# A change to a kernel

A Trainium2 kernel in raw Bass. Each change is traced through the code before it is run; then its result is given, and at the end why.

## The inputs

The reference program's inputs, by name, type and shape:

~~~text
x: float32 [2, 512, 128]
cond_256: float32 [2, 32]
L0_cond_rms_w: float32 [128]
L0_cond_wg_W: float32 [128, 8]
L0_cond_wg_b: float32 [8]
L0_cond_gg_W: float32 [32, 8]
L0_cond_gg_b: float32 [8]
L0_cond_W1: float32 [8, 128, 256]
L0_cond_b1: float32 [8, 256]
L0_cond_W2: float32 [8, 256, 256]
L0_cond_b2: float32 [8, 256]
L0_cond_W3: float32 [8, 256, 128]
L0_cond_b3: float32 [8, 128]
L0_ffn_q_w: float32 [128, 128]
L0_ffn_q_b: float32 [128]
L0_ffn_k_w: float32 [128, 64]
L0_ffn_k_b: float32 [64]
L0_ffn_v_w: float32 [128, 64]
L0_ffn_v_b: float32 [64]
L0_ffn_o_w: float32 [128, 128]
L0_ffn_o_b: float32 [128]
L0_ffn_router_w: float32 [128, 8]
L0_ffn_router_b: float32 [8]
L0_ffn_w1: float32 [8, 128, 256]
L0_ffn_b1: float32 [8, 256]
L0_ffn_w2: float32 [8, 256, 128]
L0_ffn_b2: float32 [8, 128]
L1_cond_Wqkv: float32 [384, 128]
L1_cond_bqkv: float32 [384]
L1_cond_Wout: float32 [128, 128]
L1_cond_bout: float32 [128]
L1_cond_Wc1: float32 [128, 160]
L1_cond_bc1: float32 [128]
L1_cond_Wc2: float32 [16, 128]
L1_cond_bc2: float32 [16]
L1_cond_We1: float32 [128, 32]
L1_cond_be1: float32 [128]
L1_cond_We2: float32 [128, 128]
L1_cond_be2: float32 [128]
L1_cond_ln_g: float32 [128]
L1_cond_ln_b: float32 [128]
L1_ffn_router_w: float32 [16, 128]
L1_ffn_router_b: float32 [16]
L1_ffn_w1: float32 [16, 128, 512]
L1_ffn_b1: float32 [16, 512]
L1_ffn_w2: float32 [16, 512, 128]
L1_ffn_b2: float32 [16, 128]
~~~

## The kernel

This version passes the check below. Parts that the changes do not touch are left out, as marked.

~~~python
import concourse.bass as bass
from concourse import mybir
from contextlib import ExitStack
P = 128
B, S, D = 2, 512, 128
TPB = S // P
NT = B * TPB
EA, MA = 8, 256
EB, MB = 8, 256
EC, MC = 16, 512
CAP = 160
WA = 4 * MA + 4
GA = ((1, 4), (4, 8))
NTA = tuple(2 * (b - a) + EA - 1 for a, b in GA)
S0 = EA + 3
S1 = S0 + NTA[0]
# ... lines 17 to 22 left out
H = 16
HPG = 4
NG = H // HPG
SL = 32
VW = 16
HD = (4, 8)
# ... lines 29 to 41 left out
def places(fields):
    at, out = 0, {}
# ... lines 44 to 49 left out
def build(nc, x_tok_d, xT_d, early_d, late_d, sel_d, wa_d, wb_d, wc_d, out_d):
# ... lines 51 to 53 left out
    with ctx:
        def sb(name, shape, dt=F32):
            return ctx.enter_context(nc.sbuf_tensor(name, shape, dt))
        def sem(name):
            return ctx.enter_context(nc.semaphore(name))
        packed_d = nc.dram_tensor("packed_rows", [NSLOT, ROW], F32, kind="Internal").ap()
# ... lines 60 to 65 stand in the diff
            f32_at = {name: once.enter_context(nc.sbuf_tensor(name, [P, n], F32)) for name, n in REGIONS}
        f32r_at = {name: sb(name + "_r", [P, n], F32R) for name, n in REGIONS}
        x_tok = sb("x_tok", [P, NT, D])
        xT_yT = f32_at["xT_yT"][:, :].rearrange("p (k s) -> p k s", k=2)
        xT, yT = xT_yT[:, 0, :], xT_yT[:, 1, :]
# ... lines 71 to 77 stand in the diff
        wc = [wa[:, e, 0:2 * MC] if e < EC // 2 else wc_late[:, e - EC // 2, :] for e in range(EC)]
        ident_r = sb("ident_r", [P, P], F32R)
        wgs = sb("wgs", [P, EA])
# ... lines 81 to 100 left out
        OT, aoT, tT = work[:, 3072:3584], work[:, 3584:4096], work[:, 4096:4608]
# ... lines 102 to 110 left out
        qH = sb("qH", [P, S], F32R)
        qL = sb("qL", [P, S], F32R)
        kH = sb("kH", [P, S], F32R)
        kL = sb("kL", [P, S], F32R)
        NV = B * TPB * H * VW
        v_c = sb("v_c", [P, NV + S])
# ... lines 117 to 123 stand in the diff
        rank = Ks[:, 0, 128:160].rearrange("p (t e) -> p t e", t=TPB)
        picked = Ks[:, 0, 160:224].rearrange("p (k t e) -> p k t e", k=2, t=TPB)
        ends, expert_f = Ks[0:1, 0, 224:232], Ks[0:1, 0, 232:248]
        past = Ks[0:1, 0, 256:384].rearrange("p (i e) -> p i e", e=EA)
        Qs = sb("Qs", [P, 3, S], F32R)
        Qm = sb("Qm", [P, 2, S], F32R)
# ... lines 130 to 151 left out
        coh = sb("coh", [P, TPB, H])
# ... lines 153 to 177 left out
        full = {s: sem("full_" + s) for s in SLOTS}
        taken = {s: sem("taken_" + s) for s in SLOTS}
# ... lines 180 to 182 left out
        x_in, xT_in, early_in, late_in, sel_in = (sem(n) for n in ("x_in", "xT_in", "early_in", "late_in", "sel_in"))
        wa_in = [sem(f"wa_in{e}") for e in range(EA)]
        wb_in = sem("wb_in")
        wc_in = [sem(f"wc_in{q}") for q in range(4)]
        consts_r, consts_b = sem("ident_r_ready"), sem("bf16_consts")
        zero_ready, pool_clear, clear0 = sem("zero_ready"), sem("pool_clear"), sem("cleared")
        ssq_done, var_done, sd_done = sem("ssq_done"), sem("var_done"), sem("sd_done")
        gate_w_ready = sem("gate_w_ready")
        shifted, expd, cw_ready = sem("logits_shifted"), sem("logits_expd"), sem("cw_ready")
        dve_chain = sem("dve_chain")
        oha_ready, put_a_ready, ring_set = sem("oha_ready"), sem("put_a_ready"), sem("ring_set")
# ... lines 194 to 206 stand in the diff
        put_ready, back_ready, pack_ready = sem("put_ready"), sem("back_ready"), sem("rows_to_pack")
        ZEROED = 16 * (NST // 4 + NPAIR // P // 4)
        zeroed, putted, pk_in = sem("packed_zeroed"), sem("rows_put"), [sem(f"packed_in{q}") for q in range(NST // 4)]
        eo_out, got_in = sem("results_out"), [sem(f"results_in{c}") for c in range(NT // 2)]
        out_ready, out_done = sem("out_ready"), sem("out_done")
# ... lines 212 to 214 left out
        def la(name):
            a, b = LATE_AT[name]
            return late[:, a:b]
        ident = ea("ident")
        filled_at = {}
        def wait_full(eng, key):
            s, n = filled_at[key]
            eng.wait_ge(full[s], n)
            return ps(s)
        def wait_taken(eng, key):
            s, n = filled_at[key]
            eng.wait_ge(taken[s], n)
        NAB = B * EA
        NGB = B * NG
        STEPS = NGB * TPB
        def maxima_at(i, place):
# ... lines 231 to 244 stand in the diff
            out += {NG * TPB + 5: [("aoT", 0)], NG * TPB + 6: [("proj", 0)],
# ... lines 246 to 257 stand in the diff
            early_jobs[1][at] = [half] + early_jobs[1].get(at, [])
        a_jobs = {(1, 0): [("count_a", 0)], (3, 2): [("count_a", 1)], (5, 2): [("gates_a",)],
                  (S0 - 2, 1): [("xp", 0, 0)], (S0 + 1, 1): [("xp", 0, 1)], (S0 + 5, 1): [("xp", 0, 2)],
                  (S0 + 9, 1): [("xp", 0, 3)], (S1 - 3, 0): [("xp", 1, 0)], (S1 + 1, 1): [("xp", 1, 1)],
                  (S1 + 5, 1): [("xp", 1, 2)], (S1 + 9, 1): [("xp", 1, 3)],
                  (12, 2): [("weightsT_a", 0)], (13, 2): [("bias_a", 0)], (14, 2): [("weightsT_a", 1)],
                  (15, 2): [("bias_a", 1)], (13, 0): [("field", 0)], (15, 0): [("field", 1)], (17, 0): [("field_sd",)],
                  (18, 0): [("field_fp",)], (20, 0): [("field", 2)], (22, 0): [("field", 3)], (22, 2): [("field_exp",)],
# ... lines 266 to 275 stand in the diff
                  "field_norm", "dense_a", "sum_a")
        def live(n):
# ... lines 278 to 291 left out
        ROWS, EO_ROWS = 4 * P, 2 * P
# ... lines 293 to 307 left out
        def _(pe):
            fills = {s: 0 for s in SLOTS}
            mm = nc.tensor.matmul
            def claim(key, s):
                if fills[s]:
                    pe.wait_ge(taken[s], fills[s])
                fills[s] += 1
                filled_at[key] = (s, fills[s])
                return ps(s)
            def filled(last, key):
                last.then_inc(full[filled_at[key][0]], 1)
# ... lines 319 to 349 left out
            def attention(L):
                hd = HD[L]
                src = c0 if L == 0 else x1
                def cT_(b):
                    if L:
                        wait_taken(pe, ("b2", (b + 1) * EB - 1))
                    else:
                        pe.wait_ge(c0_ready, b + 1)
                    transposes((L, "cT", b), "mi", [src[:, b * TPB + t, :] for t in range(TPB)])
                def qk(b, i):
                    wait_taken(pe, (L, "cT", b))
                    w = la("wqk0") if L == 0 else la(("wq1", "wk1")[i])
                    filled(mm(claim((L, "qk", b, i), "mi"), w, cT, start=True, stop=True), (L, "qk", b, i))
                def v(b):
                    wait_taken(pe, (L, "cT", b))
# ... lines 365 to 369 left out
                def tanh(b):
                    filled(mm(claim(("tanh", b), "mi"), la("wc1x"), cT, start=True, stop=True), ("tanh", b))
                def coh_(b):
                    wait_taken(pe, ("tanh", b))
                    p = claim(("coh", b), "mi")
                    for t in range(TPB):
                        last = mm(p[:, t * H:(t + 1) * H], tT[:, t * P:(t + 1) * P], la("wc2"), start=True, stop=True)
                    filled(last, ("coh", b))
                def vsum_(b):
                    wait_taken(pe, (L, "v", b))
                    p = claim(("vsum", b), "mi")
# ... lines 381 to 407 stand in the diff
                               (L, "max", G, qt, j))
                def place_maxima(G):
                    pe.wait_ge(MP_ready, L * NGB + G + 1)
                    p = claim((L, "mT", G), "mi")
                    for qt in range(TPB):
                        last = mm(p[:, qt * P:(qt + 1) * P], MP[:, qt, :, :].rearrange("p j s -> p (j s)"), ident_r[:, :],
                                  start=True, stop=True)
                    filled(last, (L, "mT", G))
                def scores(i, jp):
                    G, kt = divmod(i, TPB)
# ... lines 418 to 425 left out
                def values(i):
                    G, kt = divmod(i, TPB)
# ... lines 428 to 431 left out
                    p = ps("pv")
# ... lines 433 to 438 left out
                    if kt < TPB - 1:
                        last.then_inc(pv_read, 1)
                    else:
                        filled(last, (L, "pv", G))
                def turn(G):
                    wait_taken(pe, (L, "pv", G))
                    transposes((L, "o", G), "mi", [OT[:, q * P:(q + 1) * P] for q in range(TPB)])
                def aoT_(b):
                    key = (L, "aoT", b)
# ... lines 448 to 451 left out
                    wait_taken(pe, (L, "o", (b + 1) * NG - 1))
# ... lines 453 to 456 left out
                def proj(b):
                    wait_taken(pe, (L, "aoT", b))
# ... lines 459 to 467 left out
                def logits(b):
# ... lines 469 to 477 left out
                def count(b):
                    pe.wait_ge(ohb_ready, b + 1)
                    pe.wait_ge(consts_b, 2)
                    p = claim(("count", b), "mi")
                    for t in range(TPB):
                        T = b * TPB + t
                        for u in range(T + 1):
                            last = mm(p[:, t * EC:(t + 1) * EC], before_b[:, :] if u == T else ones_b[:, :],
# ... lines 486 to 498 stand in the diff
                         "maxT": place_maxima, "aoT": aoT_, "proj": proj}[name](*at)
                def main():
# ... lines 501 to 580 left out
            def bias(kind, b, rows):
# ... lines 582 to 586 left out
            def first_of(L, n, place, free):
                for name, *at in early_jobs[L].get((n, place), []):
                    if name == "max":
                        at.append(("m1" if free % 2 else "m0", "pv"))
                    second["job"](name, *at)
            pe.wait_ge(gate_w_ready, 1)
            p = claim("gl", "m0")
            for t in range(NT):
                last = mm(p[:, t * EA:(t + 1) * EA], xT[:, t * P:(t + 1) * P], wgs[:, :], start=True, stop=True)
# ... lines 596 to 601 stand in the diff
                        {"count_a": count_a, "xp": xp, "field": field, "weightsT_a": lambda b: weightsT("a", b),
                         "bias_a": lambda b: bias("a", b, ea("b3a"))}[name](*at)
                else:
                    first["job"](name, *at, *([("m1", "pv")] if name == "max" else []))
# ... lines 606 to 661 left out
                transposes((kind, q), ("pv", "mi")[n % 2], [src[tiles * q + i] for i in range(tiles)])
# ... lines 663 to 696 left out
        def _(act):
            A = nc.scalar.activation
            def field(step):
                if step == 0:
                    p = wait_full(act, "field0")
                    A(rT[:, :], p[:, 0:B], ACT.Relu, bias=la("be1")).then_inc(field_rT, 1)
                    A(bc1c[:, :], p[:, B:2 * B], ACT.Identity, bias=la("bc1")).then_inc(taken["mi"], 1)
            def field_sd_():
                act.wait_ge(field_var, 1)
                A(fsd[:, 1:2], fsd[:, 0:1], ACT.Sqrt).then_inc(field_sd, 1)
            def field_exp_():
                act.wait_ge(field_mx, 1)
                p = wait_full(act, "field3")
                A(fe[:, :], p[0:B, :], ACT.Exp, bias=fsd[:, 2:3], accum_out=fsd[:, 3:4]).then_inc(taken["mi"], 1)
# ... lines 711 to 715 left out
            A(rstd[:, :], ssq[:, :], ACT.Sqrt).then_inc(sd_done, 1)
            def a_h1(n):
# ... lines 718 to 722 left out
                last.then_inc(taken[filled_at["a1", n][0]], 1)
            def a_h2(n):
# ... lines 725 to 730 left out
                last.then_inc(taken[filled_at["a2", n][0]], 1)
            def a_out(n):
                p = wait_full(act, ("a3", n))[:, 0:P]
                if n < EA:
                    A(y_dense[:, n, :], p, ACT.Copy).then_inc(taken["m0"], 1)
                else:
# ... lines 737 to 739 left out
                    A(y_a[:, s % YRING, :], p, ACT.Copy).then_inc(taken["m0"], 1)
            def gates_a():
                act.wait_ge(shifted, 1)
                A(pr[:, :, 0:EA], lg[:, :, 0:EA], ACT.Exp).then_inc(expd, 1)
            def xp(g, q):
                p = wait_full(act, ("xp", g, q))
                n, a = min(4 * q + 4, NTA[g]) - 4 * q, xp_at(g, 4 * q)
                A(xpT[:, a:a + n, :].rearrange("p i s -> p (i s)"), p[:, 0:n * P], ACT.Copy).then_inc(taken["mi"], 1)
            def attention(L):
                def cT_(b):
                    p = wait_full(act, (L, "cT", b))
# ... lines 751 to 756 stand in the diff
                    p = wait_full(act, ("tanh", b))
                    A(tT, p, ACT.Tanh, bias=bc1c[:, b:b + 1]).then_inc(taken["mi"], 1)
# ... lines 759 to 781 stand in the diff
                        Gu, ku = divmod(i - 2, TPB)
                        act.wait_ge(pv_read, (L * NGB + Gu) * (TPB - 1) + ku + 1)
                    p = wait_full(act, (L, "s", i, jp))
                    A(E4[:, 2 * (i % 2) + jp, :, :], p, ACT.Exp, scale=float(HD[L]) ** -0.5).then_inc(taken[f"s{jp}"], 1)
                def take_values(G):
                    p = wait_full(act, (L, "pv", G))
                    A(OT, p, ACT.Copy).then_inc(taken["pv"], 1)
                def aoT_(b):
                    p = wait_full(act, (L, "aoT", b))
                    A(aoT, p, ACT.Copy).then_inc(taken[filled_at[(L, "aoT", b)][0]], 1)
                def proj(b):
                    if L == 0:
                        p = wait_full(act, ("mla", b))
                        A(mlaT[:, b * S:(b + 1) * S], p, ACT.Identity, bias=la("bo0")).then_inc(taken["mi"], 1)
                    else:
                        p = wait_full(act, ("yT", b))
                        A(yT[:, b * S:(b + 1) * S], p, ACT.Identity, bias=la("bout_col")).then_inc(taken["mi"], 1)
                def logits(b):
                    if L == 0:
                        act.wait_ge(shifted, 1 + b + 1)
                        T = slice(b * TPB, (b + 1) * TPB)
                        A(pr[:, T, 0:EB], lg[:, T, 0:EB], ACT.Exp).then_inc(expd, 1)
                def count(b):
                    act.wait_ge(gdiff, b + 1)
# ... lines 806 to 816 stand in the diff
                        exps(i, 1)
                        for k in jobs(L, i, 0):
# ... lines 819 to 880 left out
            def c_h1(e):
# ... lines 882 to 884 left out
                for c in range(FC):
                    o = LATE_AT["b1c"][0] + FC * e + c
                    last = A(hC[:, e % 2, c, :], p[:, c // 2, (c % 2) * CAP:(c % 2 + 1) * CAP], ACT.Gelu,
                             bias=late[:, o:o + 1])
                last.then_inc(taken[f"s{e % 2}"], 1)
            for kind, k in c_steps:
                if kind == "h1":
                    c_h1(k)
                elif kind != "out" and k % 2:
# ... lines 894 to 897 left out
                    to = pkT[:, k * ROWS:(k + 1) * ROWS] if kind == "pk" else \
                        eo_tok[:, 2 * k:2 * k + 2, :].rearrange("p t d -> p (t d)")
                    A(to, p, ACT.Copy).then_inc(taken[filled_at[(kind, k)][0]], 1)
        @block.vector
        def _(dve):
# ... lines 903 to 933 left out
            V.tensor_copy(before_b[:, :], ea("before")).then_inc(consts_b, 1)
# ... lines 935 to 939 left out
            pv = p[:, 0:B * EA].rearrange("p (b e) -> p b e", b=B)
# ... lines 941 to 949 left out
            pv = p[:, 0:NT * EA].rearrange("p (t e) -> p t e", e=EA)
            V.tensor_tensor(lg[:, :, 0:EA], pv, wide(rstd[:, :], EA), ALU.mult).then_inc(taken["m0"], 1)
# ... lines 952 to 1008 left out
            def sum_a(g, part):
                a, b = GA[g]
                dve.wait_ge(y_got[g], 16 * 2 * (b - a))
# ... lines 1012 to 1020 left out
                else:
                    last.then_inc(c0_ready, 1)
# ... lines 1023 to 1046 left out
            def combine(kind, n, acc):
                b, e = divmod(n, 8)
                key = ("b2", n)
# ... lines 1050 to 1061 left out
                V.tensor_copy(cwT[:, :], p[0:EA, :]).then_inc(taken["mi"], 1)
            def bias(kind, b, acc):
# ... lines 1064 to 1066 left out
                    V.tensor_copy(a, p).then_inc(taken[filled_at[(kind, "bias", b)][0]], 1)
                else:
                    dve.wait_ge(x_cond_set, 1)
                    V.tensor_tensor(a, a, p, ALU.add).then_inc(taken[filled_at[(kind, "bias", b)][0]], 1)
# ... lines 1071 to 1081 left out
                    V.tensor_copy(fpT[:, :], p[:, 0:B]).then_inc(taken["mi"], 1)
# ... lines 1083 to 1095 left out
            def attention(L):
                hd = HD[L]
                def qk(b, i):
                    p = wait_full(dve, (L, "qk", b, i))
                    dve.wait_ge(H_done, (b + 1) if L == 0 else B + 2 * b + i + 1)
                    hi, lo = (kH, kL) if i else (qH, qL)
                    bias = la("bqk0" if L == 0 else ("bq1", "bk1")[i])
                    V.scalar_tensor_tensor(lo[:, :], p, bias, hi[:, :], ALU.add, ALU.subtract).then_inc(taken["mi"], 1)
                def v(b):
                    p = wait_full(dve, (L, "v", b))
                    if L == 0 and b == 0:
                        dve.wait_ge(clear0, 1)
# ... lines 1108 to 1112 left out
                def coh_(b):
                    p = wait_full(dve, ("coh", b))
                    V.tensor_tensor(coh2[:, b, :, :], p[:, 0:TPB * H].rearrange("p (t h) -> p t h", h=H),
                                    la("bc2").unsqueeze(1).to_broadcast([P, TPB, H]), ALU.add).then_inc(taken["mi"], 1)
# ... lines 1117 to 1124 left out
                def maxima(m, half):
                    G, qt = divmod(m, TPB)
                    if G >= NGB:
                        return
                    for j in (2 * half, 2 * half + 1):
                        key = (L, "max", G, qt, j)
                        p = wait_full(dve, key)
                        V.reduce_max(mx[:, G % 2, qt, j:j + 1], p, AX.X).then_inc(taken[filled_at[key][0]], 1)
                def place(G):
                    if L == 0 and G == 0:
                        dve.wait_ge(clear0, 1)
# ... lines 1136 to 1138 left out
                    V.tensor_tensor(MP[:, :, :, 1], mx[:, G % 2, :, :], MP[:, :, :, 0], ALU.subtract).then_inc(MP_ready, 1)
                def put_maxima(G):
                    p = wait_full(dve, (L, "mT", G))
                    V.tensor_tensor(Qm[:, G % 2, :], p, Qs[:, G % 3, :], ALU.add).then_inc(taken["mi"], 1)
# ... lines 1143 to 1156 left out
                def y_(b):
                    p = wait_full(dve, ("y", b))
                    V.tensor_tensor(y[:, b * TPB:(b + 1) * TPB, :], p.rearrange("p (t d) -> p t d", t=TPB),
                                    la("bout").unsqueeze(1).to_broadcast([P, TPB, D]), ALU.add).then_inc(
                        taken[filled_at[("y", b)][0]], 1)
                def logits(b):
# ... lines 1163 to 1165 left out
                    p = wait_full(dve, (L, "logits", b))
                    V.tensor_tensor(lg[:, T, 0:n], p[:, 0:TPB * n].rearrange("p (t e) -> p t e", e=n),
                                    la(rb).unsqueeze(1).to_broadcast([P, TPB, n]), ALU.add).then_inc(taken["mi"], 1)
                    wait_taken(dve, (L, "logits", b))
# ... lines 1170 to 1184 left out
                def count(b):
                    T = slice(b * TPB, (b + 1) * TPB)
                    p = wait_full(dve, ("count", b))[:, 0:TPB * EC].rearrange("p (t e) -> p t e", e=EC)
                    V.tensor_tensor(lg[:, T, :], oh[:, 0, T, :], p, ALU.mult)
                    V.tensor_tensor(pr[:, T, :], oh[:, 1, T, :], p, ALU.mult).then_inc(taken["mi"], 1)
                    wait_taken(dve, ("count", b))
# ... lines 1191 to 1220 left out
                def main():
                    for i in range(STEPS):
                        G, kt = divmod(i, TPB)
# ... lines 1224 to 1270 left out
            for kind, k in c_steps:
# ... lines 1272 to 1279 left out
                if kind in ("pk", "eo") and k % 2 == 0:
# ... lines 1281 to 1284 left out
                    to = pkT[:, k * ROWS:(k + 1) * ROWS] if kind == "pk" else \
                        eo_tok[:, 2 * k:2 * k + 2, :].rearrange("p t d -> p (t d)")
                    V.tensor_copy(to, p).then_inc(taken[filled_at[(kind, k)][0]], 1)
# ... lines 1288 to 1297 left out
        def _(sp):
            sp.dma_start(early[:, :], early_d).then_inc(early_in, 16)
            sp.dma_start(x_tok[:, :, :], x_tok_d).then_inc(x_in, 16)
            sp.dma_start(xT[:, :], xT_d).then_inc(xT_in, 16)
            def clear_rows(g):
                n = NTA[g] * D
                sp.dma_start(x_put_d[g].rearrange("(p t) d -> p (t d)", p=P),
                             Kp[:, :, :, :].rearrange("p a j s -> p (a j s)")[:, 0:n].bitcast(F32)).then_inc(x_clear[g], 16)
            for e in range(EA):
                sp.dma_start(wa[:, e, :], wa_d[:, e, :]).then_inc(wa_in[e], 16)
                if e == 3:
                    sp.wait_ge(keys_clear, 1)
                    clear_rows(0)
            clear_rows(1)
            def rows_in(g):
                sp.wait_ge(x_put[g], 16 * 2 * (GA[g][1] - GA[g][0]))
# ... lines 1314 to 1318 left out
            def clear_packed(q):
                sp.dma_start(packed_d.rearrange("(t p) c -> p t c", p=P)[:, 4 * q:4 * q + 4, :],
                             blank[:, 0:ROW].unsqueeze(1).to_broadcast([P, 4, ROW])).then_inc(zeroed, 16)
            def clear_pairs(q):
                sp.dma_start(pair_d.rearrange("(r p) d -> p r d", p=P)[:, 4 * q:4 * q + 4, :],
# ... lines 1324 to 1329 stand in the diff
                for i in range(NTA[g]):
                    n = (S0, S1)[g] + i
                    wait_taken(sp, ("a3", n))
                    sp.dma_start(y_put_d[g][i * P:(i + 1) * P, :], y_a[:, (n - S0) % YRING, :]
                                 ).then_inc(y_out[(n - S0) % YRING], 16)
# ... lines 1335 to 1340 stand in the diff
            sp.wait_ge(zero_ready, 3)
            results(0)
            results(1)
# ... lines 1344 to 1349 stand in the diff
            sp.wait_ge(putted, 16 * 2 * NT)
            for q in range(NQ):
                sp.dma_start(pk_tok[:, 4 * q:4 * q + 4, :],
                             packed_d.rearrange("(t p) c -> p t c", p=P)[:, 4 * q:4 * q + 4, :]).then_inc(pk_in[q], 16)
            sp.wait_ge(eo_out, 16 * NST)
# ... lines 1355 to 1358 left out
            for c in range(NT // 2):
                sp.wait_ge(out_ready, c + 1)
                sp.dma_start(out_d[:, 2 * c:2 * c + 2, :], x1[:, 2 * c:2 * c + 2, :]).then_inc(out_done, 16)
            sp.wait_ge(out_done, 16 * NT // 2)
        @block.gpsimd
        def _(pool):
            blank = ao[:, :, :].rearrange("p t d -> p (t d)")
            nc.gpsimd.memset(blank[:, 0:D], 0.0).then_inc(zero_ready, 1)
# ... lines 1367 to 1372 stand in the diff
            nc.gpsimd.memset(vaug[:, :, :, :, HD[0]:HD[0] + 1], 1.0).then_inc(clear0, 1)
            pool.wait_ge(x_in, 16)
            for g in range(2):
                pool.wait_ge(x_clear[g], 16)
                pool.wait_ge(put_a_ready, g + 1)
                for t in range(*GA[g]):
                    for k in range(2):
                        pool.indirect_dma_start(out=x_put_d[g],
# ... lines 1381 to 1387 stand in the diff
                if g:
                    pool.wait_ge(c0_ready, 1)
                for t in range(*GA[g]):
                    for k in range(2):
# ... lines 1392 to 1407 stand in the diff
            for e in range(EB):
                nc.gpsimd.tensor_copy(wb_high[e], wb[:, e, 0:MB]).then_inc(wb_high_set, 1)
# ... lines 1410 to 1412 left out
            def part_mla(b):
                m = slice(b * S, (b + 1) * S)
                wait_taken(pool, ("mla", b))
                nc.gpsimd.tensor_copy(mla_high[:, m], mlaT[:, m]).then_inc(mla_high_set, 1)
# ... lines 1417 to 1426 stand in the diff
                wait_taken(pool, ("b2", n))
# ... lines 1428 to 1434 stand in the diff
                nc.gpsimd.tensor_copy(to_pack[:, 1, T, 0:D], y[:, T, :]).then_inc(pack_ready, 1)
                pool.wait_ge(put_ready, b + 1)
                pool.wait_ge(pack_ready, b + 2)
# ... lines 1438 to 1451 left out
def kernel(**inputs):
# ... lines 1453 to 1456 left out
    f4 = np.float32
    def rows(m):
# ... lines 1459 to 1483 left out
    minus = np.zeros((P, 1), f4)
    for j in range(HPG):
        minus[SL * j:SL * j + 2] = -1.0
    late = {
# ... lines 1488 to 1497 left out
        "pe": np.sin(s_[:, None] / inv[None, :]).T,
        "wout": a["L1_cond_Wout"].T, "bout_col": cols(a["L1_cond_bout"]), "bout": rep(a["L1_cond_bout"]),
        "rc_w": a["L1_ffn_router_w"].T, "rc_b": rep(a["L1_ffn_router_b"]),
        "b1c": cols(a["L1_ffn_b1"]), "b2c": cols(a["L1_ffn_b2"]),
        "ones": np.ones((P, P), f4), "minus": minus,
# ... lines 1503 to 1520 stand in the diff
    arrays = {
# ... lines 1522 to 1528 stand in the diff
        "wc": np.concatenate([chunks(a[f"L1_ffn_w{i}"]) for i in (1, 2)], 2),
    }
    arrays = {k + "_dram": np.ascontiguousarray(v) for k, v in arrays.items()}
    nc = bacc.Bacc("TRN2", target_bir_lowering=False, num_devices=1)
    args = [nc.dram_tensor(k, v.shape, mybir.dt.from_np(v.dtype), kind="ExternalInput").ap() for k, v in arrays.items()]
# ... lines 1534 to 1538 left out
~~~

## The check

Each version is built for the chip and then run in the instruction-level simulator with its race detector on. The run must end, and the outputs must be finite and agree with the reference within bounds. A version can fail by a data race, a semaphore race, a deadlock, NaN or inf, wrong values, a read of memory that it has not written, or a refusal by the build. The simulator fills memory that was never written with NaN and refuses most reads of bytes that still belong to an earlier tile. The race detector takes semaphore waits and drains, with what follows from them, as order. Queue order serves between TensorE's matmuls and transposes, except in the row-tile case below; on another engine it does not order a compute instruction's write after an earlier compute instruction's read, whatever the distance. It also counts as data races, when nothing orders them, two engines on one PSUM bank and 32-partition quadrant, reads included; two matmuls from different row tiles of one tiling mode into one bank and quadrant; and two Pool instructions in which different Q7 cores both read or both write the same 16 partitions, the cores being counted from each operand's start partition. A wait on an engine's compute instruction covers its earlier compute instructions. Most reads of SBUF or PSUM bytes last written under another tensor's name are refused, padding included.

## Change 1, to the kernel above

~~~diff
--- before.py
+++ after.py
@@ -60,6 +60,8 @@
         x_put_d, y_put_d = ([nc.dram_tensor(f"{kind}_pairs{g}", [NTA[g] * P, D], F32, kind="Internal").ap()
                              for g in range(2)] for kind in ("x", "y"))
         pair_d = nc.dram_tensor("result_pairs", [NPAIR, D], F32, kind="Internal").ap()
+        parts_d = [[[nc.dram_tensor(f"{kind}_parts{L}{b}", [H, 3, HD[L], S], F32R, kind="Internal").ap() for kind in "qk"]
+                    for b in range(B)] for L in range(2)]
         REGIONS = (("xT_yT", 2 * B * S), ("wa", EA * WA), ("wb", EB * 2 * MB), ("wc_late", EC // 2 * 2 * MC),
                    ("work", 4608))
         with ExitStack() as once:
@@ -71,7 +73,7 @@
         mlaT = xT
         early = sb("early", [P, EARLY_N])
         late = sb("late", [P, LATE_N])
-        sel = sb("sel", [P, NG, 4, P], F32R)
+        sel = sb("sel", [P, 4, P], F32R)
         wa = f32_at["wa"][:, :].rearrange("p (e n) -> p e n", e=EA)
         wb = f32_at["wb"][:, :].rearrange("p (e n) -> p e n", e=EB)
         wc_late = f32_at["wc_late"][:, :].rearrange("p (e n) -> p e n", e=EC // 2)
@@ -117,7 +119,7 @@
         vaug = v_c[:, 0:NV].rearrange("p (b t h v) -> p b t h v", b=B, t=TPB, h=H)
         cT = v_c[:, NV:NV + S]
         Kp = sb("Kp", [P, 3, HPG, S], F32R)
-        Ks = sb("Ks", [P, 2, S])
+        Ks = sb("Ks", [P, 1, S])
         over = Ks[:, 0, 0:32].rearrange("p (e t) -> p e t", e=EA)
         tiles_of, first_at = Ks[:, 0, 32:40], Ks[:, 0, 40:48]
         below = Ks[:, 0, 64:128].rearrange("p (e f) -> p e f", e=EA)
@@ -194,13 +196,14 @@
         x_put, y_got = ([sem(f"{n}{g}") for g in range(2)] for n in ("x_rows_put", "y_rows_got"))
         xp_in = [[sem(f"xp_in{g}_{q}") for q in range(TPB)] for g in range(2)]
         y_out = [sem(f"y_rows_out{r}") for r in range(YRING)]
-        c0_ready, keys_clear = sem("c0_ready"), sem("keys_clear")
+        c0_ready, keys_clear, keys_set = sem("c0_ready"), sem("keys_clear"), sem("keys_set")
         x_clear = [sem(f"x_rows_clear{g}") for g in range(2)]
         wb_high_set, wb_split = sem("wb_high_set"), sem("wb_split")
         mla_high_set, mla_split = sem("mla_high_set"), sem("mla_split")
         field_rT, field_var, field_sd, field_fp = sem("field_rT"), sem("field_var"), sem("field_sd"), sem("field_fp")
         field_mx, field_exp = sem("field_mx"), sem("field_exp")
-        H_done, Kp_set, MP_ready, pv_read = sem("high_parts"), sem("Kp_set"), sem("maxima_placed"), sem("exps_used")
+        H_done, MP_ready, pv_read = sem("high_parts"), sem("maxima_placed"), sem("exps_used")
+        parts_out, stacks_in = sem("parts_out"), [sem(f"stacks_in{i}") for i in range(3)]
         coh_e, x_cond_set = sem("coh_expd"), sem("x_plus_cond")
         ohb_ready = sem("ohb_ready")
         gdiff, gexp = sem("gate_difference"), sem("gate_exp")
@@ -231,14 +234,15 @@
             n = 3 if i in (TPB - 1, TPB) else 2
             first = 2 * (i + TPB + 1) + (0 if i < TPB else 1 if i == TPB else 2)
             return [divmod(h, 2) for h in (range(first, first + 1) if place == 0 else range(first + 1, first + n))]
-        KEYS = NGB - 3
+        PARTS_OUT, STACK_IN = 16 * 6, 16 * 2 * HPG
+        def stack_loads(L, G):
+            n = sum(1 for l in range(L + 1) for g in range(1 - l, NGB if l < L else G + 1) if g % 3 == G % 3)
+            return STACK_IN * n
         def jobs(L, i, place):
             G, kt = divmod(i, TPB)
-            more = G + 2 < NGB
             if place == 0:
-                return [("sum_a", 1, 0)] * (L == 0 and i == 4) + {0: [("stackK2", G + 2)] * (more and G > 0), 1: [("stackQ", G + 2)] * more,
-                        2: [("turn", G - 1)] * (G > 0),
-                        3: [("maxT", G + 1)] * (G + 1 < NGB)}[kt]
+                return [("sum_a", 1, 0)] * (L == 0 and i == 4) + {2: [("turn", G - 1)] * (G > 0),
+                                                                  3: [("maxT", G + 1)] * (G + 1 < NGB)}.get(kt, [])
             out = ({4: [("sum_a", 1, 1)], 5: [("cT", 1)], 6: [("qk", 1, 0)], 9: [("v", 1)]},
                    {1: [("vsum", 0)], 2: [("cT", 1)], 5: [("qk", 1, 0)], 6: [("qk", 1, 1)], 9: [("tanh", 1)],
                     10: [("coh", 1)], 13: [("v", 1)], 14: [("vsum", 1)]})[L].get(i, [])
@@ -246,12 +250,10 @@
                     NG * TPB + 9: [("y", 0)] * L,
                     **({STEPS - 6: [("logits", 0)], STEPS - 4: [("count", 0)]} if L else
                        {STEPS - 4: [("logits", 0)], STEPS - 2: [("weightsT", 0)], STEPS - 1: [("bias", 0)]})}.get(i, [])
-            return out + [("stackK", G + 3)] * (kt == TPB - 1 and G + 3 < NGB)
+            return out
         halves = [("max", m, half) for m in range(TPB) for half in range(2)]
         early_jobs = {1: {(8, 0): [("cT", 0)], (8, 1): [("qk", 0, 0)], (9, 0): [("qk", 0, 1)],
-                       (9, 1): [("stackK", 0), ("stackK2", 0)], (10, 1): [("stackQ", 0)], (11, 0): [("v", 0)],
-                       (11, 1): [("stackK", 1), ("stackK2", 1)], (12, 1): [("stackQ", 1)], (13, 0): [("tanh", 0)],
-                       (13, 1): [("stackK", 2), ("stackK2", 2)], (14, 1): [("place", 0), ("coh", 0)],
+                       (10, 1): [("v", 0)], (13, 0): [("tanh", 0)], (14, 1): [("place", 0), ("coh", 0)],
                        (15, 0): [("maxT", 0), ("max", TPB, 0)], (15, 1): [("max", TPB, 1)]}}
         for k, half in enumerate(halves):
             at = (11 + k // 2, k % 2)
@@ -266,10 +268,10 @@
                   (24, 0): [("field_norm",)],
                   **{(16 + k, 2): [("dense_a", 2 * k), ("dense_a", 2 * k + 1)] for k in range(EA // 2)},
                   (34, 0): [("sum_a", 0, None)], (34, 2): [("cT", 0)], (35, 2): [("qk", 0, 0), ("v", 0)],
-                  (36, 2): [("stackK", 0), ("stackQ", 0), ("stackK2", 0)],
-                  (37, 2): [("max", 0, 0), ("max", 0, 1), ("stackK", 1), ("stackK2", 1)],
-                  (38, 2): [("max", 1, 0), ("max", 1, 1), ("stackQ", 1)],
-                  (39, 2): [("max", 2, 0), ("max", 2, 1), ("stackK", 2), ("stackK2", 2)],
+                  (36, 2): [("stackK",), ("stackQ",)],
+                  (37, 2): [("max", 0, 0), ("max", 0, 1)],
+                  (38, 2): [("max", 1, 0), ("max", 1, 1)],
+                  (39, 2): [("max", 2, 0), ("max", 2, 1)],
                   (40, 2): [("max", 3, 0), ("max", 3, 1), ("place", 0), ("max", TPB, 0), ("maxT", 0), ("max", TPB, 1)]}
         WARM_A = {(38, "max"): 1, (39, "max"): 3, (40, "max"): 3, (40, "maxT"): 3}
         A_ONLY = ("count_a", "gates_a", "xp", "weightsT_a", "bias_a", "field", "field_sd", "field_fp", "field_exp",
@@ -381,27 +383,24 @@
                     for t in range(TPB):
                         last = mm(p[:, 0:P], la("ones"), vaug[:, b, t, :, 0:hd], start=(t == 0), stop=(t == TPB - 1))
                     filled(last, ("vsum", b))
-                def stack(G, i):
-                    b, g = divmod(G, NG)
-                    if G == 0:
-                        pe.wait_ge(sel_in, 16 * (L + 1))
-                    wait_taken(pe, (L, "qk", b, L))
-                    hi, lo = ((kH, kL), (qH, qL))[i] if L else (qH, qL)
+                def first_stack(i):
+                    if i == 0:
+                        pe.wait_ge(sel_in, 16)
+                    wait_taken(pe, (L, "qk", 0, 0))
                     w = (2, 0)[i]
-                    key = (L, "stack", G, i)
-                    p = claim(key, "pv" if L == 0 and G == 0 and i else "mi")
-                    mm(p, sel[:, g, w, :], hi[:, :], start=True, stop=False)
-                    filled(mm(p, sel[:, g, w + 1, :], lo[:, :], start=False, stop=True), key)
+                    p = claim(("stack", i), "pv" if i else "mi")
+                    mm(p, sel[:, w, :], qH[:, :], start=True, stop=False)
+                    filled(mm(p, sel[:, w + 1, :], qL[:, :], start=False, stop=True), ("stack", i))
                 def maxima(m, half, slots=("m0", "m1")):
                     G, qt = divmod(m, TPB)
                     if G >= NGB:
                         return
                     if qt == 0 and half == 0:
-                        wait_taken(pe, (L, "stack", G, 1))
-                    if qt == 0 and half == 1 and G < 3:
-                        wait_taken(pe, (L, "stack", G, 0))
-                    if qt == 0 and G >= 3:
-                        pe.wait_ge(Kp_set, HPG * (L * KEYS + G - 3) + 2 * (half + 1))
+                        if L == 0 and G == 0:
+                            wait_taken(pe, ("stack", 0))
+                            wait_taken(pe, ("stack", 1))
+                        else:
+                            pe.wait_ge(stacks_in[G % 3], stack_loads(L, G))
                     for j in (2 * half, 2 * half + 1):
                         p = claim((L, "max", G, qt, j), slots[j % 2])
                         filled(mm(p, Qs[:, G % 3, qt * P:(qt + 1) * P], Kp[:, G % 3, j, :], start=True, stop=True),
@@ -486,13 +485,11 @@
                                       ohb[:, u, :], start=(u == 0), stop=(u == T))
                     filled(last, ("count", b))
                 def job(name, *at):
-                    if name == "stackK":
-                        stack(at[0], 0)
-                    elif name == "stackQ":
-                        stack(at[0], 1)
+                    if name in ("stackK", "stackQ"):
+                        first_stack(("stackK", "stackQ").index(name))
                     elif name == "max":
                         maxima(*at)
-                    elif name not in ("stackK2", "place", "sum_a"):
+                    elif name not in ("place", "sum_a"):
                         {"y": y_, "logits": logits, "count": count, "weightsT": lambda b: weightsT("b", b),
                          "bias": lambda b: bias("b", b, la("b2b")), "cT": cT_, "qk": qk, "v": v, "tanh": tanh,
                          "coh": coh_, "vsum": vsum_, "turn": turn,
@@ -596,6 +593,7 @@
             filled(last, "gl")
             first = attention(0)
             pe.wait_ge(consts_r, 1)
+            pe.wait_ge(keys_set, 1 + HPG)
             def a_job(name, *at):
                 if name in A_ONLY:
                     if name in ("count_a", "xp", "field", "weightsT_a", "bias_a"):
@@ -751,6 +749,8 @@
                     A(cT, p, ACT.Copy).then_inc(taken["mi"], 1)
                 def qk(b, i):
                     p = wait_full(act, (L, "qk", b, i))
+                    if L or b:
+                        act.wait_ge(parts_out, PARTS_OUT * (B * L + b))
                     hi = kH if i else qH
                     A(hi[:, :], p, ACT.Identity, bias=la("bqk0" if L == 0 else ("bq1", "bk1")[i])).then_inc(H_done, 1)
                 def tanh(b):
@@ -759,23 +759,16 @@
                 def coh_(b):
                     wait_taken(act, ("coh", b))
                     A(coh[:, :, :], coh2[:, b, :, :], ACT.Exp, scale=-1.0).then_inc(coh_e, 1)
-                def stackK(G, half):
-                    if G >= 3:
-                        if half == 0:
-                            p = wait_full(act, (L, "stack", G, 0))
-                            if L * KEYS + G > 4:
-                                act.wait_ge(Kp_set, HPG * (L * KEYS + max(G - 4, 0)))
-                            A(Ks[:, G % 2, :], p, ACT.Identity, bias=la("minus")).then_inc(taken["mi"], 1)
-                        return
-                    p = wait_full(act, (L, "stack", G, 0))
-                    for j in (2 * half, 2 * half + 1):
+                def stackK():
+                    act.wait_ge(keys_set, 1 + HPG)
+                    p = wait_full(act, ("stack", 0))
+                    for j in range(HPG):
                         r = slice(SL * j, SL * (j + 1))
-                        last = A(Kp[r, G % 3, j, :], p[r, :], ACT.Identity, bias=la("minus")[r, :])
-                    if half:
-                        last.then_inc(taken["mi"], 1)
-                def stackQ(G):
-                    p = wait_full(act, (L, "stack", G, 1))
-                    A(Qs[:, G % 3, :], p, ACT.Copy).then_inc(taken[filled_at[(L, "stack", G, 1)][0]], 1)
+                        last = A(Kp[r, 0, j, :], p[r, :], ACT.Identity, bias=la("minus")[r, :])
+                    last.then_inc(taken["mi"], 1)
+                def stackQ():
+                    p = wait_full(act, ("stack", 1))
+                    A(Qs[:, 0, :], p, ACT.Copy).then_inc(taken["pv"], 1)
                 def exps(i, jp):
                     G, kt = divmod(i, TPB)
                     if jp == 0 and kt != 1 and i:
@@ -806,11 +799,9 @@
                     T = slice(b * TPB, (b + 1) * TPB)
                     A(gate[:, 1, T], gden[:, T], ACT.Exp).then_inc(gexp, 1)
                 def job(name, *at):
-                    if name in ("stackK", "stackK2"):
-                        stackK(at[0], int(name == "stackK2"))
-                    elif name in ("cT", "qk", "tanh", "coh", "stackQ", "aoT", "proj", "logits", "count"):
+                    if name in ("cT", "qk", "tanh", "coh", "stackK", "stackQ", "aoT", "proj", "logits", "count"):
                         {"logits": logits, "count": count, "cT": cT_, "qk": qk, "tanh": tanh, "coh": coh_,
-                         "stackQ": stackQ, "aoT": aoT_, "proj": proj}[name](*at)
+                         "stackK": stackK, "stackQ": stackQ, "aoT": aoT_, "proj": proj}[name](*at)
                 def main():
                     for i in range(STEPS):
                         exps(i, 0)
@@ -1324,6 +1315,33 @@
                              blank[:, 2 * D:3 * D].unsqueeze(1).to_broadcast([P, 4, D])).then_inc(zeroed, 16)
             def weights_b(e):
                 sp.dma_start(wb[:, e, :], wb_d[:, e, :]).then_inc(wb_in, 16)
+            def parts(L, b):
+                if L == 0:
+                    sp.wait_ge(H_done, b + 1)
+                    wait_taken(sp, (0, "qk", b, 0))
+                    n = H * HD[0]
+                    sources = [[t[n * i:n * (i + 1), :] for t in (qH, qL)] for i in range(2)]
+                else:
+                    for i in range(2):
+                        sp.wait_ge(H_done, B + 2 * b + i + 1)
+                        wait_taken(sp, (1, "qk", b, i))
+                    sources = [(qH[:, :], qL[:, :]), (kH[:, :], kL[:, :])]
+                for (high, low), to, which in zip(sources, parts_d[L][b], ((0, 0, 1), (0, 1, 0))):
+                    for i, w in enumerate(which):
+                        sp.dma_start(to[:, i, :, :], (high, low)[w]).then_inc(parts_out, 16)
+            def stacks(L, G):
+                b, g = divmod(G, NG)
+                sp.wait_ge(parts_out, PARTS_OUT * (B * L + b + 1))
+                if G >= 3:
+                    wait_taken(sp, (L, "s", TPB * (G - 3) + TPB - 1, 1))
+                elif L:
+                    wait_taken(sp, (0, "s", TPB * (NGB - 3 + (G - NGB) % 3) + TPB - 1, 1))
+                for j in range(HPG):
+                    r = slice(SL * j + 2, SL * j + 2 + 3 * HD[L])
+                    q, k = (t[HPG * g + j, :, :, :].rearrange("i d s -> (i d) s") for t in parts_d[L][b])
+                    sp.dma_start(Qs[r, G % 3, :], q).then_inc(stacks_in[G % 3], 16)
+                    sp.dma_start(Kp[r, G % 3, j, :], k).then_inc(stacks_in[G % 3], 16)
+            STACKS_AFTER = {S1 + 10: (parts, 0), S1 + 11: (stacks, 1), S1 + 12: (stacks, 2)}
             beside = [(clear_packed, q) for q in range(NST // 4)] + [(clear_pairs, q) for q in range(NPAIR // P // 4)] \
                 + [(weights_b, e) for e in range(EB)]
             def results(g):
@@ -1335,6 +1353,9 @@
                     if n - S0 < len(beside):
                         transfer, k = beside[n - S0]
                         transfer(k)
+                    if n in STACKS_AFTER:
+                        transfer, k = STACKS_AFTER[n]
+                        transfer(0, k)
             rows_in(0)
             sp.dma_start(late[:, :], late_d).then_inc(late_in, 16)
             rows_in(1)
@@ -1344,6 +1365,16 @@
             sp.wait_ge(ring_set, sum(NTA))
             for q in (0, 1):
                 sp.dma_start(wa[:, 4 * q:4 * q + 4, 0:2 * MC], wc_d[:, 4 * q:4 * q + 4, :]).then_inc(wc_in[q], 16)
+            stacks(0, 3)
+            parts(0, 1)
+            for G in range(4, NGB):
+                stacks(0, G)
+            parts(1, 0)
+            for G in range(4):
+                stacks(1, G)
+            parts(1, 1)
+            for G in range(4, NGB):
+                stacks(1, G)
             wait_taken(sp, (1, "pv", B * NG - 1))
             for q in (2, 3):
                 sp.dma_start(wc_late[:, 4 * q - 8:4 * q - 4, :], wc_d[:, 4 * q:4 * q + 4, :]).then_inc(wc_in[q], 16)
@@ -1367,6 +1398,7 @@
             nc.gpsimd.memset(blank[:, D:ROW], float(2 * NPAIR)).then_inc(zero_ready, 1)
             nc.gpsimd.memset(blank[:, ROW:], 0.0).then_inc(zero_ready, 1)
             nc.gpsimd.memset(Kp[:, :, :, :].rearrange("p a j s -> p (a j s)").bitcast(F32), 0.0).then_inc(keys_clear, 1)
+            nc.gpsimd.memset(Qs[:, :, :].rearrange("p a s -> p (a s)").bitcast(F32), 0.0).then_inc(keys_set, 1)
             nc.gpsimd.memset(MP[:, :, :, :].rearrange("p a j s -> p (a j s)").bitcast(F32), 0.0)
             nc.gpsimd.memset(vaug[:, :, :, :, :], 0.0).then_inc(pool_clear, 1)
             pool.wait_ge(pool_clear, 1)
@@ -1381,7 +1413,9 @@
                                                 out_offset=bass.IndirectOffsetOnAxis(ap=put_a[:, k, t:t + 1], axis=0),
                                                 in_=x_tok[:, t, :], in_offset=None, bounds_check=NTA[g] * P - 1,
                                                 oob_is_err=False).then_inc(x_put[g], 16)
-            pool.dma_start(sel[:, :, :, :].rearrange("p g w s -> p (g w s)"), sel_d[:, 0, :]).then_inc(sel_in, 16)
+            pool.dma_start(sel[:, :, :].rearrange("p w s -> p (w s)"), sel_d).then_inc(sel_in, 16)
+            for j in range(HPG):
+                nc.gpsimd.memset(Kp[SL * j:SL * j + 2, :, j, :].bitcast(F32), -1.0).then_inc(keys_set, 1)
             for g in range(2):
                 for r in range(YRING):
                     pool.wait_ge(y_out[r], 16 * len(range(r, sum(NTA[:g + 1]), YRING)))
@@ -1392,16 +1426,6 @@
                         pool.indirect_dma_start(out=back_a[g][:, t - GA[g][0], k, :], out_offset=None, in_=y_put_d[g],
                                                 in_offset=bass.IndirectOffsetOnAxis(ap=put_a[:, k, t:t + 1], axis=0),
                                                 bounds_check=NTA[g] * P - 1, oob_is_err=False).then_inc(y_got[g], 16)
-            def place_keys(L, groups):
-                for G in groups:
-                    wait_taken(pool, (L, "stack", G, 0))
-                    for j in range(HPG):
-                        rows = slice(SL * j, SL * (j + 1))
-                        nc.gpsimd.tensor_copy(Kp[rows, G % 3, j, :], Ks[rows, G % 2, :]).then_inc(Kp_set, 1)
-                        pool.wait_ge(Kp_set, HPG * (L * KEYS + G - 3) + j + 1)
-            for g in range(2):
-                pool.wait_ge(y_got[g], 16 * 2 * (GA[g][1] - GA[g][0]))
-            place_keys(0, range(3, 4))
             pool.wait_ge(c0_ready, 2)
             nc.gpsimd.tensor_tensor(x1[:, :, :], x_tok[:, :, :], c0[:, :, :], ALU.add).then_inc(x_cond_set, 1)
             pool.wait_ge(wb_in, 16 * EB)
@@ -1417,10 +1441,7 @@
                 pool.wait_ge(mla_high_set, b + 1)
                 nc.gpsimd.tensor_tensor(mla_low[:, m], mlaT[:, m], mla_high[:, m], ALU.subtract).then_inc(mla_split, 1)
             pool.wait_ge(wb_split, EB)
-            place_keys(0, range(4, NGB))
             part_mla(0)
-            wait_full(pool, (0, "stack", B * NG - 1, 1))
-            pool.dma_start(sel[:, :, :, :].rearrange("p g w s -> p (g w s)"), sel_d[:, 1, :]).then_inc(sel_in, 16)
             part_mla(1)
             pool.wait_ge(zeroed, ZEROED)
             for n in (NAB - 2, NAB - 1):
@@ -1428,7 +1449,6 @@
             nc.gpsimd.tensor_copy(to_pack[:, :, :, D], la("pair").rearrange("p (k t) -> p k t", k=2)
                                   ).then_inc(pack_ready, 1)
             pool.wait_ge(pack_ready, 1)
-            place_keys(1, range(3, NGB))
             for b in range(B):
                 T = slice(b * TPB, (b + 1) * TPB)
                 wait_taken(pool, ("y", b))
@@ -1503,18 +1523,16 @@
         "pair": (2 * (np.arange(NT)[None, None, :] * P + np.arange(P)[:, None, None])
                  + np.arange(2)[None, :, None]).reshape(P, 2 * NT).astype(f4),
     }
-    sel = np.zeros((P, 2, NG, 4, P), f4)
-    for L in range(2):
-        for g in range(NG):
-            for j in range(HPG):
-                for d in range(HD[L]):
-                    q = (g * HPG + j) * HD[L] + d
-                    k = q + (H * HD[0] if L == 0 else 0)
-                    s0, s1, s2 = (SL * j + 2 + i * HD[L] + d for i in range(3))
-                    sel[q, L, g, 0, [s0, s1]] = 1
-                    sel[q, L, g, 1, s2] = 1
-                    sel[k, L, g, 2, [s0, s2]] = 1
-                    sel[k, L, g, 3, s1] = 1
+    sel = np.zeros((P, 4, P), f4)
+    for j in range(HPG):
+        for d in range(HD[0]):
+            q = j * HD[0] + d
+            k = q + H * HD[0]
+            s0, s1, s2 = (SL * j + 2 + i * HD[0] + d for i in range(3))
+            sel[q, 0, [s0, s1]] = 1
+            sel[q, 1, s2] = 1
+            sel[k, 2, [s0, s2]] = 1
+            sel[k, 3, s1] = 1
     def chunks(w):
         e, k, n = w.shape
         return w.reshape(e, k // P, P, n).transpose(2, 0, 1, 3).reshape(P, e, -1)
@@ -1522,7 +1540,7 @@
         "x_tok": x.reshape(NT, P, D).transpose(1, 0, 2), "xT": x.T,
         "early": np.concatenate([early[n] for n, _ in EARLY], 1),
         "late": np.concatenate([late[n] for n, _ in LATE], 1),
-        "sel": sel.reshape(P, 2, -1),
+        "sel": sel.reshape(P, -1),
         "wa": np.concatenate([chunks(a[f"L0_cond_W{i}"]) for i in (1, 2, 3)]
                              + [cols(a[f"L0_cond_b{i}"]).reshape(P, EA, 2) for i in (1, 2)], 2),
         "wb": np.concatenate([chunks(a[f"L0_ffn_w{i}"]) for i in (1, 2)], 2),
~~~

### Trace

1. The hunks in order.
 - DRAM `parts_d[L][b]` for q and k is added, each `[16, 3, HD, 512]`.
 - `sel` shrinks to `[P, 4, P]` and `Ks` to `[P, 1, S]`.
 - Semaphores: `keys_set`, `parts_out` and `stacks_in[0..2]` come in, `Kp_set` goes.
 - `stack_loads` replaces `KEYS`. The `stackK`, `stackQ` and `stackK2` jobs go, except one pair at (36, 2).
 - PE: `first_stack` replaces `stack`. `maxima` waits on `stacks_in`. `pe.wait_ge(keys_set, 1 + HPG)` is added before `a_job`.
 - ACT: `qk` waits on `parts_out`, and `stackK`/`stackQ` are cut down to group 0.
 - SP: `parts`, `stacks` and `STACKS_AFTER` are added, plus calls after the wc loads.
 - Pool: a Qs memset is added, the sel load becomes one DMA, and four Kp memsets to -1.0 are added. `place_keys` and the second sel load are removed.
 - Host: `sel` is built for layer 0, group 0 only.

2. Row layout. Does the DMA path give the rows that the selection matmuls gave? For q, `which` is (0, 0, 1): high, high, low. The host sel had s0 and s1 from high and s2 from low. For k it is (0, 1, 0), where sel had s0 and s2 high and s1 low. Destination rows are `SL*j+2` onward: 12 rows in layer 0 and 24 in layer 1, so the last is 32j+25, inside 32. Layer 0 has q in rows 0:64 and k in 64:128, since `n = 16*4 = 64`. Layout agrees. Source `[64, 512]` against `to[:, i, :, :]` of `[16, 4, 512]` holds equal element counts in the same order. How the builder treats the differing ranks is not printed.

3. Counts. Each `parts` call issues 2 × 3 DMAs at 16, which is 96 = `PARTS_OUT`. Each `stacks` call issues 8 DMAs at 16, which is 128 = `STACK_IN`. `stack_loads(0,1)` counts g=1 and gives 128. For (0,3), g starts at 1, so only 3 counts, giving 128 on slot 0. For (1,0) it counts 3, 6 and 0, giving 384. Last trip (1,7), slot 1: layer 0 has 1, 4, 7 and layer 1 has 1, 4, 7, so 768. SP issues exactly these. Could a later group's DMAs fill an earlier wait on the same semaphore? The load of G waits for `("s", 4*(G-3)+3, 1)` to be taken, which follows the maxima of G-3. That closes it.

4. Reuse of the sources and slots. ACT overwrites qH for (0, b=1) after `parts_out >= 96`, and for (1, 0) after 192. DVE's write of qL waits on `H_done`, which follows that ACT write. For a slot's refill, the PE scores of G-3 are finished, and DVE's `Qm = p + Qs` precedes the scores that use Qm. At L=1, G=0 the index is NGB-3+(0-8)%3 = 5+1 = 6, the last layer 0 user of slot 0. G=1 gives 5+2 = 7 and G=2 gives 5+0 = 5. All three are right.

5. Who writes Qs and Kp first? Kp is zeroed, then serves SP as the zero source in `clear_rows`, then receives -1.0 in rows 32j and 32j+1. The -1.0 memsets must follow the `clear_rows` reads. Pool passes `pool.wait_ge(x_clear[g], 16)` for both g before them, so the DMA reads are over. The earlier full Kp memset is covered by `pool.wait_ge(pool_clear, 1)`, which waits on a later Pool instruction. The start partitions 0, 32, 64 and 96 are aligned. Qs rows outside the loads get zeros from the new memset.

6. The wait on `keys_set`. Its increments are 1 from the Qs memset, near the start of Pool's program, and `HPG` = 4 from the loop `for j in range(HPG)`, so 5 is the total. PE needs all 5 at:
 `first = attention(0)` / `pe.wait_ge(consts_r, 1)` / `pe.wait_ge(keys_set, 1 + HPG)` / `def a_job(name, *at):`.
 This is a statement of the PE program itself, not of a job body, so it is issued right after the "gl" matmuls and before any job that `a_job` dispatches.

7. What must Pool pass before its fifth increment? In order: `pool_clear`, `x_in`, then for each of g = 0 and g = 1 `x_clear[g]`, `pool.wait_ge(put_a_ready, g + 1)` and that group's indirect puts, then the sel DMA, and only then the four memsets. `put_a_ready` must therefore reach 2 first. `x_clear` comes from SP, which waits only on `keys_clear` before it, so that part is free.

8. Does `put_a_ready` need PE work beyond "gl"? DVE's lines for it are left out. The scatter offsets `put_a[:, k, t]` place each token's row in its expert's region, after counting earlier tokens for the same expert. That count crosses partitions. The Trainium skill's VectorE page says the datapath has no cross-partition path for reductions, and the printed Pool program computes no counts before the puts. The counting job on PE is `("count_a", 0)` at (1, 0) and `("count_a", 1)` at (3, 2), both in `a_jobs` and dispatched through `a_job`. Its layer 1 twin `count` multiplies with `before_b` and `ones_b` in the same manner. `xp` at S0-2 = 9 then reads the put rows. So DVE needs the `count_a` results, and those matmuls come after the PE wait of step 6.

9. Could `count_a` be called before the wait? Between `filled(last, "gl")` and `a_job` the lines are printed in full: `attention(0)` only defines functions, then the two waits. Just before "gl" stand the definition of `first_of` and the wait on `gate_w_ready`, and no earlier line calls `count_a`. PE is an in-order stream, so a wait blocks what follows. The circle is PE waits `keys_set` 5 → Pool waits `put_a_ready` → DVE waits the count's `full` → PE's `count_a`, behind its own wait. With `keys_set` at 1 and no other incrementer, nothing breaks it.

10. Was the old code free of this? The old first `sel_in` load stood at the same place in Pool, but PE waited for `sel_in` only in `stack`, first at (36, 2), after the counts. The new `first_stack` keeps that. ACT's own `keys_set` wait inside `stackK` is also late, at (36, 2). Only the PE wait sits ahead of the counts.

11. Remaining places. SP's `parts(0, 0)` at n = S1+10 = 34 waits for `H_done` from step 35. PE's path there needs `sum_a(0)`, whose rows were sent in group 0, so that order looks free. Removing Pool's `place_keys` drops its `y_got` waits; `c0_ready >= 2` remains before x1 is written. The smaller sel and Ks free space.

12. Weighing. The layout, counts and slot reuse of the new DMA path close. The first fault met is the PE wait of step 6, at the start of phase A on every schedule. Its only unseen link is DVE's use of the counts, which the purpose of the offsets makes very probable. The forecast is a hang with PE, Pool and DVE waiting on each other.

Verdict before the run: it deadlocks (chance of passing: 6 in 100).

### Result

The version was refused by the build.

~~~text
ValueError: only gpsimd can initiate dmas that cast (dtypes that differ, or float32r to float32r), but attempted to cast in_=AP(tensor=SBTensorHandle(name='qH', shape=VecI64([128, 512]), dtype=dt.float32r, base_partition=0, manual_sbuf_range=None, manual_base_name=None, donated_from=None), offset=0, ap=[[512, 64], [1, 512]], const_val=None, runtime_checks=(), dep_tracking_offset=None) to out=AP(tensor=DRamTensorHandle(name='q_parts00', shape=VecI64([16, 3, 4, 512]), dtype=dt.float32r, base_partition=0, manual_sbuf_range=None, manual_base_name=None, donated_from=None), offset=0, ap=[[6144, 16], [512, 4], [1, 512]], const_val=None, runtime_checks=(), dep_tracking_offset=None)
  line 1288, in build: @block.sync
  line 1364, in _: results(1)
  line 1358, in results: transfer(0, k)
  line 1331, in parts: sp.dma_start(to[:, i, :, :], (high, low)[w]).then_inc(parts_out, 16)
~~~

## Trying a fix

The build refuses an SP DMA from `qH`, dt.float32r, [128, 512], into `q_parts00`, also dt.float32r: the message counts float32r to float32r as a cast, which only gpsimd may issue. The first call is `parts(0, 0)`, reached from `results(1)` through `STACKS_AFTER`. The change brought it in with `F32R` in `parts_d` and the uncast source; both loads in `stacks` repeat the slip into `Qs` and `Kp`. The bytes only need moving, so both sides should be F32, as `clear_rows` already does with `.bitcast(F32)`; the DMAs stay on SP. Steps 6 to 9 also give a likely hang at PE's `keys_set` wait, which belongs in `first_stack`. Pool's -1.0 memsets start at 32j, so for j above 0 Q7 core 0 writes partitions that another core wrote in the unawaited `clear0` memset of `vaug`; Pool must wait for it.

~~~diff
--- before.py
+++ after.py
@@ -61,5 +61,5 @@
                              for g in range(2)] for kind in ("x", "y"))
         pair_d = nc.dram_tensor("result_pairs", [NPAIR, D], F32, kind="Internal").ap()
-        parts_d = [[[nc.dram_tensor(f"{kind}_parts{L}{b}", [H, 3, HD[L], S], F32R, kind="Internal").ap() for kind in "qk"]
+        parts_d = [[[nc.dram_tensor(f"{kind}_parts{L}{b}", [H, 3, HD[L], S], F32, kind="Internal").ap() for kind in "qk"]
                     for b in range(B)] for L in range(2)]
         REGIONS = (("xT_yT", 2 * B * S), ("wa", EA * WA), ("wb", EB * 2 * MB), ("wc_late", EC // 2 * 2 * MC),
@@ -387,4 +387,5 @@
                     if i == 0:
                         pe.wait_ge(sel_in, 16)
+                        pe.wait_ge(keys_set, 1 + HPG)
                     wait_taken(pe, (L, "qk", 0, 0))
                     w = (2, 0)[i]
@@ -594,5 +595,4 @@
             first = attention(0)
             pe.wait_ge(consts_r, 1)
-            pe.wait_ge(keys_set, 1 + HPG)
             def a_job(name, *at):
                 if name in A_ONLY:
@@ -1329,5 +1329,5 @@
                 for (high, low), to, which in zip(sources, parts_d[L][b], ((0, 0, 1), (0, 1, 0))):
                     for i, w in enumerate(which):
-                        sp.dma_start(to[:, i, :, :], (high, low)[w]).then_inc(parts_out, 16)
+                        sp.dma_start(to[:, i, :, :], (high, low)[w].bitcast(F32)).then_inc(parts_out, 16)
             def stacks(L, G):
                 b, g = divmod(G, NG)
@@ -1340,6 +1340,6 @@
                     r = slice(SL * j + 2, SL * j + 2 + 3 * HD[L])
                     q, k = (t[HPG * g + j, :, :, :].rearrange("i d s -> (i d) s") for t in parts_d[L][b])
-                    sp.dma_start(Qs[r, G % 3, :], q).then_inc(stacks_in[G % 3], 16)
-                    sp.dma_start(Kp[r, G % 3, j, :], k).then_inc(stacks_in[G % 3], 16)
+                    sp.dma_start(Qs[r, G % 3, :].bitcast(F32), q).then_inc(stacks_in[G % 3], 16)
+                    sp.dma_start(Kp[r, G % 3, j, :].bitcast(F32), k).then_inc(stacks_in[G % 3], 16)
             STACKS_AFTER = {S1 + 10: (parts, 0), S1 + 11: (stacks, 1), S1 + 12: (stacks, 2)}
             beside = [(clear_packed, q) for q in range(NST // 4)] + [(clear_pairs, q) for q in range(NPAIR // P // 4)] \
@@ -1415,4 +1415,5 @@
                                                 oob_is_err=False).then_inc(x_put[g], 16)
             pool.dma_start(sel[:, :, :].rearrange("p w s -> p (w s)"), sel_d).then_inc(sel_in, 16)
+            pool.wait_ge(clear0, 1)
             for j in range(HPG):
                 nc.gpsimd.memset(Kp[SL * j:SL * j + 2, :, j, :].bitcast(F32), -1.0).then_inc(keys_set, 1)
~~~

All SP transfers of the parts now name F32 on both sides, so the cast refusal should go. The moved wait still precedes every PE read of `Kp` and `Qs`, but follows the counts; the Pool wait is on an instruction issued earlier, so it cannot hang. Open risks are the [64, 512] source against a [16, 4, 512] destination, a build rule on float32r operands filled by F32 DMAs, and SBUF space. These weigh about as much as the repair. Chance of passing: 57 in 100.

The patched version passed the check.

The pass confirms the F32 views: the plain copies stay on SP, so the patch cures the refusal for the check, and the [64, 512] against [16, 4, 512] shapes are accepted. It was not run on a chip. Neither the `keys_set` hunk nor the `clear0` hunk was tested alone, and the hang rests on left-out DVE lines, so neither second fault is proven. No part of the change is given up.

## Why change 1 failed

The deciding rule is the one in the message. The Trainium skill's page on DMA agrees: a float32r source is read as float32, so a float32r destination always casts, and casting is SWDGE only. Before the change, SP's `clear_rows` read `Kp` through a float32 view into an F32 tensor, and the F32R `sel` was loaded by Pool, so the printed lines kept to the rule. The copied words are those that ACT and DVE already wrote as float32r.

On a chip. The build refuses this version, so no program exists and nothing reaches a chip.

The trace in hindsight. Step 2 went wrong: it checked row order and element counts of `sp.dma_start(to[:, i, :, :], (high, low)[w])` but not whether SP may issue it between these dtypes. Step 3 counted the `stacks` DMAs and skipped their dtypes too. The printed `clear_rows` and the load of `sel` hinted at the rule.

Step 12 was wrong to call the PE wait the first fault met. The hang of steps 6 to 10 was not run, since the refusal comes first. The patched version has the wait in `first_stack` and passes, which fits the circle but does not prove it.

Step 5 closed too early. It ordered the `Kp` bytes but ignored Q7 cores: the memset of `vaug` to 1.0 starts at partition 0, and three of the new `Kp` memsets start at 32, 64 and 96. Pool's printed waits between them are on `x_in`, `x_clear` and `put_a_ready`, none on `clear0`. A race there is likely, and was not run.

To carry over. When a change adds DMAs on SP or ACT, check the dtype of both sides: dtypes that differ count as a cast, and so does a float32r destination even from a float32r source. Such a DMA needs the gpsimd queue or, where only the bytes must move, views of one same dtype other than float32r on both sides, such as float32.
